# A change to a kernel

A Trainium2 kernel in raw Bass. Each change is traced through the code before it is run; then its result is given, and at the end why.

## The inputs

From the reference program:

~~~python
kernel_name = 'mk_seq_preln_d2_jaxref_r8_2a11ef'
~~~

The reference program's inputs, by name, type and shape:

~~~text
L0_attn_x: float32 [1, 1024, 256]
L0_attn_Wq: float32 [256, 256]
L0_attn_bq: float32 [256]
L0_attn_Wk: float32 [256, 256]
L0_attn_bk: float32 [256]
L0_attn_Wv: float32 [256, 256]
L0_attn_bv: float32 [256]
L0_attn_Wo: float32 [256, 256]
L0_attn_bo: float32 [256]
L0_ffn_wq_gate: int32 [704, 256]
L0_ffn_s_gate: float32 [704]
L0_ffn_wq_up: int32 [704, 256]
L0_ffn_s_up: float32 [704]
L0_ffn_wq_down: int32 [256, 704]
L0_ffn_s_down: float32 [256]
L1_attn_Wq: float32 [256, 256]
L1_attn_Wk: float32 [256, 256]
L1_attn_Wv: float32 [256, 256]
L1_attn_Wo: float32 [256, 256]
L1_ffn_gate_w: float32 [256, 768]
L1_ffn_up_w: float32 [256, 768]
L1_ffn_down_w: float32 [768, 256]
L1_ffn_gate_scale: float32 [768]
L1_ffn_up_scale: float32 [768]
L1_ffn_down_scale: float32 [256]
~~~

## The kernel

This version passes the check below. Parts that the changes do not touch are left out, as marked.

~~~python
from contextlib import ExitStack
import numpy as np
import concourse.bass as bass
from concourse import mybir
P = 128
T, C = 1024, 256
NH, HD = 16, 16
HID0, HID1 = 704, 768
NT = T // P
CH = 512
NC = T // CH
CJ = C // P
G = 4
NG = NH // G
TPC = CH // P
LAYERS = 2
HT = 6
STRIP = 32
NEG = -3.0e38
EPS = 1e-5
COL_BV = 0
COL_S0 = COL_BV + CJ
COL_SD0 = COL_S0 + 2 * HT
COL_S1 = COL_SD0 + CJ
N_COLS = COL_S1 + 2 * HT
ZERO_POINT = 128.0
SCALE = float(HD) ** -0.5
TWO_ONES = float(np.array([0x3F803F80], np.uint32).view(np.float32)[0])
F32, BF16, FP16, I32 = mybir.dt.float32, mybir.dt.bfloat16, mybir.dt.float16, mybir.dt.int32
ALU = mybir.AluOpType
ACT = mybir.ActivationFunctionType
AX_X = mybir.AxisListType.X
Q_PARTS = (0, 0, 0, 1, 1, 2)
K_PARTS = (2, 0, 1, 0, 1, 0)
QK_ROWS = len(Q_PARTS) * HD
ALIBI_ROWS = (3, 0)
MAX_ROWS = 2
X_PIECES = (slice(0, 2), slice(2, TPC), slice(TPC, NT))
TAIL_GAP = 32
K_MAX = [QK_ROWS + a for a in ALIBI_ROWS]
K_EXP = [k + MAX_ROWS for k in K_MAX]
def qk_job(n):
    return n // 2 % CJ, n // (2 * CJ), n % 2
N_QK = CJ * NC * 2
def hid_rows(layer, ht):
    return min(P, (HID0, HID1)[layer] - ht * P)
FFN_C = (1, 0)
TURN_ORDER = [t for c in FFN_C for t in range(TPC * c, TPC * (c + 1))]
TURNS_BEHIND = (2, 3)
DOWN_ORDER = ((4, 5, 0, 1, 2, 3, 6, 7), (4, 5, 6, 7, 0, 1, 2, 3))
LN_PAIRS = ((0, 1, 2, 3), (2, 3, 0, 1), (2, 0, 1, 3), (2, 3, 0, 1))
XN_BASE = (0, NT, NT + TPC, 2 * NT + TPC)
E_BANK = {"on": 5, "turn": 6, "wo": 4}
E_STEPS = {(1, 1): [("on", 4)], (2, 0): [("turn", 4)], (2, 1): [("on", 5)], (2, 2): [("wo", 4)],
           (3, 0): [("turn", 5)], (3, 1): [("on", 6)], (3, 2): [("wo", 5), ("turn", 6)],
           (4, 2): [("on", 7), ("wo", 6), ("turn", 7), ("wo", 7)]}
E_JOBS = [job for at in sorted(E_STEPS) for job in E_STEPS[at]]
E_ON_ACT = [("turn", 6), ("turn", 7)]
E_ON_DVE = [job for job in E_JOBS if job not in E_ON_ACT]
def ring_a_jobs():
    jobs = []
    for L in range(LAYERS):
# ... lines 63 to 66 left out
        if L == 0:
            jobs.append(("cols",))
        jobs += [("v", L, t) for t in range(NT)]
        if L == 0:
            jobs += [(w, k) for w in ("gateT", "upT", "downT") for k in range(HT // 2)]
            jobs += [("w1T", m) for m in range(4)]
        gates = [("gate", L, c, ht) for c in FFN_C for ht in range(HT)]
        turns = [("ffnT", L, t) for t in TURN_ORDER] if L == 0 else []
        jobs += [("onT", L, t) for t in range(TPC - 1)] + turns[0:TPC] + [("onT", L, TPC - 1)]
        jobs += gates[0:TURNS_BEHIND[L]] + turns[TPC:] + gates[TURNS_BEHIND[L]:]
    return jobs
def ring_b_jobs():
    jobs = []
    for L in range(LAYERS):
        jobs += [("qk", L, n) for n in range(N_QK)]
        if L == 0:
            jobs.append(("bias",))
        ups = [("up", L, c, ht) for c in FFN_C for ht in range(HT)]
        turns = [("ffnT", L, t) for t in TURN_ORDER] if L == 1 else []
        for t in range(TPC + 2):
            if t < TPC:
                jobs.append(("on", L, t))
            if t >= 2:
                jobs.append(("wo", L, t - 2))
# ... lines 91 to 95 left out
A_AT = {job: n for n, job in enumerate(ring_a_jobs())}
B_AT = {job: n for n, job in enumerate(ring_b_jobs())}
def max_items(c):
    items = []
    if c > 0:
        items += [(qt, 0, (h,), 0, CH * c) for qt in range(TPC) for h in range(G)]
    for qt in reversed(range(TPC)):
        keys = P * (qt + 1)
        per = CH // keys
        items += [(qt, 1, tuple(range(h, h + per)), CH * c, keys) for h in range(0, G, per)]
    return items
CGS = [(0, 0), (1, 0), (2, 0), (0, 1), (1, 1), (2, 1), (3, 1), (3, 0)]
N_CG = len(CGS)
M_BANKS = 3
T_LAG = 2
TURN_AHEAD = 5
FIRST_HALF_AFTER = 6
QK_FIRST = 2
WARM = 26
COLS_BEFORE = 4
V_FIRST = (5, 2)
FIRST_TURN_AHEAD = 7
FFN0_AFTER = 2
W1_AFTER = 4
FIRST_MAX_BEFORE = (N_QK, 6)
PV_LAG = 1
# ... lines 122 to 133 left out
    def upto(n):
        nonlocal done
        while done < min(n, len(entries)):
            order.append(entries[done])
            done += 1
    turned = {e[1]: n + 1 for n, e in enumerate(entries) if e[0] == "turn"}
    def wide(s):
        cg, kt = exp_steps()[s]
        return (CH - max(kt * P - CGS[cg][1] * CH, 0)) / CH
# ... lines 143 to 147 left out
    def pace(w):
        here = max(y for x, y in needed if x <= w)
        for x0, y0 in needed:
            for x1, y1 in needed:
                if x0 <= w < x1:
                    here = max(here, y0 + (y1 - y0) * (w - x0) / (x1 - x0))
        return int(here)
    last = len(exp_steps()) - TPC
    def early(s, place):
        order.extend(("early",) + job for job in E_STEPS.get((s - last, place), []))
# ... lines 158 to 175 left out
def exp_steps():
    return [(cg, kt) for cg in range(N_CG) for kt in range(TPC * (CGS[cg][1] + 1))]
STEPS = exp_steps()
ORDER = attention_order()
N_MAX = sum(e[0] in ("max", "turn") for e in ORDER)
LAST_STEP = {cg: max(s for s, x in enumerate(STEPS) if x[0] == cg) for cg in range(N_CG)}
def step_span(s):
    cg, kt = STEPS[s]
    g, c = CGS[cg]
    return g, c, kt, max(kt * P - c * CH, 0), kt * P >= c * CH
STEEP = [h for h in range(NH) if (P - 1) * 2.0 ** (-0.5 * (h + 1)) > 80.0]
TRI = [s for s in range(len(STEPS)) if step_span(s)[4]]
TRI_AT = {s: n for n, s in enumerate(TRI)}
N_TRI = len(TRI)
# ... lines 190 to 204 left out
def two_layer_kernel(nc, a, out, tail):
    with ExitStack() as ctx:
        def sb(name, shape, dt):
            return ctx.enter_context(nc.sbuf_tensor(name, shape, dt))
        def sem(name):
            return ctx.enter_context(nc.semaphore(name))
        ps = ctx.enter_context(nc.psum_tensor("ps", [P, 8, CH], F32))
        x = sb("x", [P, NT, C], F32)
        xn = sb("xn", [P, NT, C], F32)
        xnT = sb("xnT", [P, CJ, T], F32)
# ... lines 215 to 239 left out
        s1 = cols[:, COL_S1:COL_S1 + 2 * HT].rearrange("p (m k) -> p m k", m=2)
# ... lines 241 to 245 left out
        def half_words(words):
            return words.bitcast(BF16).rearrange("p (r q) -> p r q", r=3)
# ... lines 248 to 251 left out
        d0 = flat[:, 2 * HT * C:2 * HT * C + CJ * HID0].rearrange("p (j i) -> p j i", j=CJ)
        gu0T = sb("gu0T", [P, 2, CJ, HID0], F32)
        d0T = sb("d0T", [P, HT, C], F32)
# ... lines 255 to 268 left out
        ident = sb("ident", [P, P], F32)
# ... lines 270 to 274 left out
        fT = q_flat.bitcast(F32)[:, 0:HT * T].rearrange("p (k t) -> p k t", k=HT)
        f3 = [q_flat[:, n * HT * T:(n + 1) * HT * T].rearrange("p (k t) -> p k t", k=HT) for n in range(2)] + [kS[:, 0:HT]]
        f_whole, f_rest = prob[:, :, 0], prob[:, :, 1]
        y = prob[:, :, 2, 0:C]
        sg = rest
# ... lines 280 to 290 left out
        a_full, a_free = sem("a_full"), sem("a_free")
        b_full, b_free = sem("b_full"), sem("b_free")
# ... lines 293 to 298 left out
        e_full, e_free, e_turned = sem("e_full"), sem("e_free"), sem("e_turned")
# ... lines 300 to 312 left out
        f_done = sem("f_done")
# ... lines 314 to 320 left out
        N_STEP = len(STEPS)
        def e_made(L, kind, t):
            return L * len(E_JOBS) + E_JOBS.index((kind, t)) + 1
        def e_left(engine, L, kind, t):
            if (kind, t) in E_ON_ACT:
                engine.wait_ge(e_turned, L * len(E_ON_ACT) + E_ON_ACT.index((kind, t)) + 1)
            else:
                engine.wait_ge(e_free, L * len(E_ON_DVE) + E_ON_DVE.index((kind, t)) + 1)
        def attn_w(L, m):
            if L == 0:
                return w0p[:, m] if m < 2 else w0[:, m]
            return w1T[:, m]
        def hidden_span(n):
            return slice(FFN_C[n // HT] * CH, (FFN_C[n // HT] + 1) * CH)
        def by_dim(row):
            return row.rearrange("p (m h d) -> p m d h", m=CJ, d=HD)
        def dim_first(row):
            return row.rearrange("p (m d h) -> p m d h", m=CJ, d=HD)
# ... lines 339 to 357 left out
            def spread(L, k):
                mt, c, w = qk_job(k)
                heads = slice(mt * NH // CJ, (mt + 1) * NH // CJ)
                for part, done in enumerate((hi_done, mid_done, lo_done)):
                    sp.wait_ge(done, L * N_QK + k + 1)
                    for r, stands in enumerate((Q_PARTS, K_PARTS)[w]):
                        if stands == part:
                            rows = slice(r, QK_ROWS, len(Q_PARTS))
                            dst = qS[rows, c, heads, :] if w == 0 else kS[rows, heads, c * CH:(c + 1) * CH]
                            sp.dma_start(dst, part_slots[k][:, part]).then_inc(stacked[k], 16)
            def spread_max(L, cg):
                g, c = CGS[cg]
                sp.wait_ge(mT_done, L * N_CG + cg + 1)
                sp.dma_start(qS[K_MAX[L]:K_EXP[L], c, g * G:(g + 1) * G, :], mT[:, cg % 2, :]).then_inc(m_stacked[cg % 2], 16)
# ... lines 372 to 399 left out
            def chain(ins):
                ins.then_inc(consts_step, 1)
                k[0] += 1
                pool.wait_ge(consts_step, k[0])
# ... lines 404 to 415 left out
            def round_columns(w, top, dst, cols):
                chain(nc.gpsimd.tensor_scalar(top[:, cols], top[:, cols], 2.0 ** -6, 1.5 * 2.0 ** 20, ALU.max, ALU.mult))
                chain(nc.gpsimd.tensor_tensor(w[:, cols], w[:, cols], top[:, cols], ALU.add))
                chain(nc.gpsimd.tensor_tensor(w[:, cols], w[:, cols], top[:, cols], ALU.subtract))
                chain(nc.gpsimd.tensor_scalar(top[:, cols], w[:, cols], 0.55 * 2.0 ** 120, 0.0, ALU.mult, ALU.mult))
                return nc.gpsimd.tensor_tensor(dst[:, cols], w[:, cols], top[:, cols], ALU.add)
            def round_down(quarter):
                if quarter == 0:
                    pool.wait_ge(w8_exp, 3)
                wide = HT * C // NG
                ins = round_columns(w8_down[0], w8_down[1], d1[:, :, :].rearrange("p k i -> p (k i)"),
                                    slice(quarter * wide, (quarter + 1) * wide))
                if quarter == NG - 1:
                    ins.then_inc(w8_round, 1)
            def cut_triangles(L):
                for s in TRI:
                    g, c, kt, off, _ = step_span(s)
                    if L == 1 and c == NC - 1 and off == 0:
                        round_down(g)
                    n = L * N_STEP + s
                    for pair in range(G // 2):
                        pool.wait_ge(s_free, 2 * n + pair + 1)
                        square = prob[:, n % 3, 2 * pair:2 * pair + 2, off:off + P]
                        nc.gpsimd.affine_select(out=square, in_=square, compare_op=ALU.is_ge, fill=0.0, base=0,
                                                pattern=[[0, 2], [1, P]], channel_multiplier=-1).then_inc(tri_done, 1)
# ... lines 441 to 507 left out
        def _(pe):
            def take_a(job):
                n = A_AT[job]
                if n >= 4:
                    pe.wait_ge(a_free, n - 3)
                return ps[:, n % 4]
            def take_b(job):
                n = B_AT[job]
                if n >= 4:
                    pe.wait_ge(b_free, n - 3)
                return ps[:, 4 + n % 4]
            def projection_v(L, t):
                bank = take_a(("v", L, t))
                for j in range(CJ):
                    mmi = nc.tensor.matmul(bank[:, 0:C], xnT[:, j, t * P:(t + 1) * P], attn_w(L, 2)[:, j, :],
                                           start=j == 0, stop=j == CJ - 1)
                mmi.then_inc(a_full, 1)
            def ln_transposes(job, ln, half, L, take, full):
                for t in range(TPC * half, TPC * (half + 1)):
                    bank = take((job, L, t))
                    if ln % 2 and t >= TPC:
                        pe.wait_ge(xn_pool, ln // 2 * TPC + t - TPC + 1)
                    else:
                        pe.wait_ge(xn_done, XN_BASE[ln] + t + 1)
                    for j in range(CJ):
                        mmi = nc.tensor.transpose(bank[:, j * P:(j + 1) * P], xn[:, t, j * P:(j + 1) * P], ident[:])
                    mmi.then_inc(full, 1)
            def turn_w1(m):
                bank = take_a(("w1T", m))
                if m == 0:
                    pe.wait_ge(w1_in, 16 * 4)
                for jo in range(CJ):
                    for ji in range(CJ):
                        mmi = nc.tensor.transpose(bank[:, ji * C + jo * P:ji * C + (jo + 1) * P],
                                                  w1r[:, m, jo, ji * P:(ji + 1) * P], ident[:])
                mmi.then_inc(a_full, 1)
            def turn_gate_up(m, k):
                bank = take_a((("gateT", "upT")[m], k))
                pe.wait_ge(ffn0_w, m * HT + 2 * k + 2)
                for i in range(2):
                    r = hid_rows(0, 2 * k + i)
                    for j in range(CJ):
                        mmi = nc.tensor.transpose(bank[:, j * C + i * P:j * C + i * P + r],
                                                  g0[0:r, m, 2 * k + i, j * P:(j + 1) * P], ident[0:r, 0:r])
                mmi.then_inc(a_full, 1)
            def turn_down(k):
                bank = take_a(("downT", k))
                pe.wait_ge(ffn0_w, 2 * HT + CJ)
                for i in range(2):
                    r = hid_rows(0, 2 * k + i)
                    for j in range(CJ):
                        mmi = nc.tensor.transpose(bank[0:r, i * C + j * P:i * C + (j + 1) * P],
                                                  d0[:, j, (2 * k + i) * P:(2 * k + i) * P + r], ident[:])
                mmi.then_inc(a_full, 1)
            def side_job(L, n):
                if n < NT:
                    projection_v(L, n)
                elif L == 0 and n < NT + HT:
                    turn_gate_up((n - NT) // (HT // 2), (n - NT) % (HT // 2))
                elif L == 0 and n < NT + HT + HT // 2:
                    turn_down(n - NT - HT)
                elif L == 0 and n < NT + HT + HT // 2 + 4:
                    turn_w1(n - NT - HT - HT // 2)
# ... lines 571 to 660 left out
            def query_major(bank, t):
                for g in range(NG):
                    mmi = nc.tensor.transpose(bank[:, g * P:(g + 1) * P], oT[:, g, t * P:(t + 1) * P], ident[:])
                return mmi
            def dim_major(bank, t):
                for j in range(CJ):
                    mmi = nc.tensor.transpose(bank[:, j * P:(j + 1) * P], xn[:, t, j * P:(j + 1) * P], ident[:])
                return mmi
            def times_wo(L, bank, t):
                for j in range(CJ):
                    mmi = nc.tensor.matmul(bank[:, 0:C], onT[:, t % 2, j], attn_w(L, 3)[:, j, :], start=j == 0, stop=j == CJ - 1)
                return mmi
            def early_job(L, kind, t):
                bank = ps[:, E_BANK[kind]]
                if t > TPC:
# ... lines 676 to 682 left out
                    e_left(pe, L, "on", t)
                    mmi = dim_major(bank, t)
                else:
                    e_left(pe, L, "turn", t)
                    mmi = times_wo(L, bank, t)
                mmi.then_inc(e_full, 1)
            def out_projection(L):
                pe.wait_ge(o_taken, (L + 1) * N_CG)
                pe.wait_ge(s_free, 2 * (L + 1) * N_STEP)
                for t in range(TPC + 2):
                    if t < TPC:
                        bank = take_b(("on", L, t))
                        if t == 0:
                            e_left(pe, L, "on", NT - 1)
                        if t == 1:
                            e_left(pe, L, "turn", NT - 1)
                        query_major(bank, t).then_inc(b_full, 1)
                    if 1 <= t <= TPC:
                        bank = take_a(("onT", L, t - 1))
                        pe.wait_ge(b_free, B_AT["on", L, t - 1] + 1)
                        dim_major(bank, t - 1).then_inc(a_full, 1)
                    if t >= 2:
                        bank = take_b(("wo", L, t - 2))
                        if t == 2:
                            e_left(pe, L, "wo", NT - 1)
                        pe.wait_ge(a_free, A_AT["onT", L, t - 2] + 1)
                        times_wo(L, bank, t - 2).then_inc(b_full, 1)
                    if t == TPC - 1:
                        ln_transposes("ffnT", 2 * L + 1, FFN_C[0], L, *((take_a, a_full) if L == 0 else (take_b, b_full)))
            def ffn(L):
                ring = (take_a, a_full) if L == 0 else (take_b, b_full)
                if L == 1:
                    pe.wait_ge(w8_round, 2)
                for c in FFN_C:
                    for ht in range(HT):
                        if (c, ht) == (FFN_C[0], TURNS_BEHIND[L]):
                            ln_transposes("ffnT", 2 * L + 1, FFN_C[1], L, *ring)
                        r = hid_rows(L, ht)
                        for m, (name, take, full) in enumerate((("gate", take_a, a_full), ("up", take_b, b_full))):
                            bank = take((name, L, c, ht))
                            if L == 0 and ht == 0:
                                pe.wait_ge(a_free, A_AT["ffnT", L, (c + 1) * TPC - 1] + 1)
                            if L == 1 and ht == 0:
                                pe.wait_ge(b_free, B_AT["ffnT", L, (c + 1) * TPC - 1] + 1)
                            if L == 0:
                                for j in range(CJ):
                                    mmi = nc.tensor.matmul(bank[0:r, :], gu0T[:, m, j, ht * P:ht * P + r],
                                                           xnT[:, j, c * CH:(c + 1) * CH], start=j == 0, stop=j == CJ - 1)
                            else:
                                for j in range(CJ):
                                    for s in range(2):
                                        mmi = nc.tensor.matmul(bank[:, :], gu1[:, m, j, ht * P:(ht + 1) * P],
                                                               xhl[:, j, s, c * CH:(c + 1) * CH],
                                                               start=j + s == 0, stop=j == CJ - 1 and s == 1)
                            mmi.then_inc(full, 1)
                for n, t in enumerate(DOWN_ORDER[L]):
                    bank = take_b(("down", L, t))
                    chunk = FFN_C.index(t // TPC)
                    if L == 0:
                        pe.wait_ge(f_done, (chunk + 1) * HT)
                        for ht in range(HT):
                            r = hid_rows(0, ht)
                            mmi = nc.tensor.matmul(bank[:, 0:C], fT[0:r, ht, t * P:(t + 1) * P], d0T[0:r, ht, :],
                                                   start=ht == 0, stop=ht == HT - 1)
                    else:
                        if n == 0:
                            pe.wait_ge(w8_round, 3)
                        for s, done in enumerate((f_hi, f_mid, f_lo)):
                            pe.wait_ge(done, (chunk + 1) * HT)
                            for ht in range(HT):
                                mmi = nc.tensor.matmul(bank[:, 0:C], f3[s][:, ht, t * P:(t + 1) * P], d1[:, ht, :],
                                                       start=s + ht == 0, stop=s == 2 and ht == HT - 1)
                    mmi.then_inc(b_full, 1)
            def turn_bqk():
                bank = take_a(("bqk_cols",))
                pe.wait_ge(bqk_turned, 1)
                nc.tensor.transpose(bank[:, 0:2 * CJ], bqk_dims, ident[0:2 * CJ, 0:2 * CJ]).then_inc(a_full, 1)
            def turn_cols():
                bank = take_a(("cols",))
                pe.wait_ge(rows_in, 16 * 8)
                nc.tensor.transpose(bank[:, 0:N_COLS], col_rows[:], ident[0:N_COLS, 0:N_COLS]).then_inc(a_full, 1)
            pe.wait_ge(consts, 1)
            turn_bqk()
# ... lines 766 to 805 left out
        def _(act):
# ... lines 807 to 810 left out
            def bank_a(job):
                n = A_AT[job]
                act.wait_ge(a_full, n + 1)
                return ps[:, n % 4]
            def drain_transposed(job, L, tiles=range(NT)):
                for t in tiles:
                    bank = bank_a((job, L, t))
                    nc.scalar.copy(xnT[:, :, t * P:(t + 1) * P], bank[:, 0:C].rearrange("p (j t) -> p j t", j=CJ)).then_inc(a_free, 1)
            def qk_parts(L):
                def middle(m):
                    act.wait_ge(b_free, B_AT["qk", L, m] + 1)
                    nc.scalar.copy(part_slots[m][:, 1], rest[:, m % 2]).then_inc(mid_done, 1)
# ... lines 823 to 839 left out
            def turn_w0(m):
                act.wait_ge(w0_in[m], 16)
                for j in range(CJ):
                    nc.scalar.copy(dim_first(w0p[:, m, j]), by_dim(w0[:, m, j])).then_inc(w0_turned, 1)
            act.wait_ge(b0_in, 16 * 2)
            nc.scalar.copy(bqk_dims.rearrange("r (d h) -> r d h", d=HD), bqk_rows[:, :].rearrange("r (h d) -> r d h", d=HD)).then_inc(bqk_turned, 1)
            bank = bank_a(("bqk_cols",))
            nc.scalar.copy(bqk[:, :, :].rearrange("p w j -> p (w j)"), bank[:, 0:2 * CJ]).then_inc(a_free, 1)
            turn_w0(0)
            for L in range(LAYERS):
                drain_transposed("xnT", L, range(TPC))
                if L == 0:
                    turn_w0(1)
                    act.wait_ge(a_free, A_AT[("bqk_cols",)] + 1)
                qk_parts(L)
                if L == 0:
                    act.wait_ge(ones_v, 1)
                for t in range(NT):
                    bank = bank_a(("v", L, t))
                    nc.scalar.copy(v1[:, t, :, 0:HD], bank[:, 0:C].rearrange("p (h d) -> p h d", h=NH)).then_inc(a_free, 1)
                if L == 0:
                    for m, name in enumerate(("gateT", "upT")):
                        for k in range(HT // 2):
                            bank = bank_a((name, k))
                            w = hid_rows(0, 2 * k) + hid_rows(0, 2 * k + 1)
                            nc.scalar.copy(gu0T[:, m, :, 2 * k * P:2 * k * P + w],
                                           bank.rearrange("p (j o) -> p j o", j=CJ)[:, :, 0:w]).then_inc(a_free, 1)
                    for k in range(HT // 2):
                        bank = bank_a(("downT", k))
                        r = hid_rows(0, 2 * k + 1)
                        if r == P:
                            nc.scalar.copy(d0T[:, 2 * k:2 * k + 2].rearrange("p k o -> p (k o)"), bank).then_inc(a_free, 1)
                        else:
                            nc.scalar.copy(d0T[:, 2 * k], bank[:, 0:C])
                            nc.scalar.copy(d0T[0:r, 2 * k + 1], bank[0:r, C:2 * C]).then_inc(a_free, 1)
                    for m in range(4):
                        bank = bank_a(("w1T", m))
                        if m < 2:
                            for j in range(CJ):
                                ins = nc.scalar.copy(dim_first(w1T[:, m, j]), by_dim(bank[:, j * C:(j + 1) * C]))
                            ins.then_inc(a_free, 1)
                        else:
                            nc.scalar.copy(w1T[:, m].rearrange("p j o -> p (j o)"), bank).then_inc(a_free, 1)
                nc.scalar.activation(warm[:], nhalf[:, 0:1], ACT.Exp)
                def take_o(s):
                    cg = STEPS[s][0]
                    if s == LAST_STEP[cg]:
                        if L == 1 and cg == 0:
                            act.wait_ge(w8_round, 2)
                        act.wait_ge(pv_done, L * N_STEP + s + 1)
                        g, c = CGS[cg]
                        nc.scalar.copy(oT[:, g, c * CH:(c + 1) * CH], ps[:, 7]).then_inc(o_taken, 1)
                for s in range(N_STEP):
                    off = step_span(s)[3]
                    n = L * N_STEP + s
                    if n >= 3:
                        act.wait_ge(pv_done, n - 2)
                    if s == 2:
                        for k in (4, 5):
                            act.wait_ge(stacked[k], 16 * len(Q_PARTS) * (L + 1))
                    for pair in range(G // 2):
                        m = 2 * n + pair
                        act.wait_ge(s_full, m + 1)
                        nc.scalar.activation(prob[:, n % 3, 2 * pair:2 * pair + 2, off:CH],
                                             ps[:, 2 * (m % 2):2 * (m % 2) + 2, off:CH], ACT.Exp, scale=SCALE).then_inc(s_free, 1)
                    if s >= PV_LAG:
                        take_o(s - PV_LAG)
                for s in range(N_STEP - PV_LAG, N_STEP):
                    take_o(s)
                for kind, t in E_ON_ACT:
                    act.wait_ge(e_full, e_made(L, kind, t))
                    nc.scalar.copy(onT[:, t % 2].rearrange("p j q -> p (j q)"), ps[:, E_BANK[kind], 0:C]).then_inc(e_turned, 1)
                nc.scalar.activation(warm[:], nhalf[:, 0:1], ACT.Silu)
                def transposed_half(half):
                    tiles = range(TPC * half, TPC * (half + 1))
                    if L == 0:
                        drain_transposed("ffnT", L, tiles)
                        return
                    for t in tiles:
                        job = B_AT["ffnT", L, t]
                        act.wait_ge(b_full, job + 1)
                        nc.scalar.copy(xhl[:, :, 0, t * P:(t + 1) * P],
                                       ps[:, 4 + job % 4, 0:C].rearrange("p (j t) -> p j t", j=CJ)).then_inc(fx_hi, 1)
                def hidden_hi(n):
                    if n >= 0:
                        act.wait_ge(f_done, NC * HT + n + 1)
                        nc.scalar.copy(f3[0][:, n % HT, hidden_span(n)], f_whole[:, n % 3]).then_inc(f_hi, 1)
                def hidden_mid(n):
                    if n >= 0:
                        act.wait_ge(f_left, n + 1)
                        nc.scalar.copy(f3[1][:, n % HT, hidden_span(n)], f_rest[:, n % 3]).then_inc(f_mid, 1)
                for t in range(TPC):
                    if t == TPC - 1:
                        transposed_half(FFN_C[0])
                    bank = bank_a(("onT", L, t))
                    if t >= 2:
                        act.wait_ge(b_full, B_AT["wo", L, t - 2] + 1)
                    else:
                        act.wait_ge(e_full, e_made(L, "wo", NT - 2 + t))
                    nc.scalar.copy(onT[:, t % 2].rearrange("p j q -> p (j q)"), bank[:, 0:C]).then_inc(a_free, 1)
                if L == 1:
                    act.wait_ge(ffn1s_in, 16)
                for i, c in enumerate(FFN_C):
                    for ht in range(HT):
                        if (i, ht) == (0, TURNS_BEHIND[L]):
                            transposed_half(FFN_C[1])
                        r = hid_rows(L, ht)
                        n = (L * NC + i) * HT + ht
                        bank = bank_a(("gate", L, c, ht))
                        if n >= 2:
                            act.wait_ge(f_done, n - 1)
                        scale = 1.0 if L == 0 else s1[:, 0, ht:ht + 1]
                        nc.scalar.activation(sg[0:r, n % 2], bank[0:r], ACT.Silu, scale=scale).then_inc(a_free, 1)
                        if L == 1:
                            hidden_hi(i * HT + ht - 1)
                            hidden_mid(i * HT + ht - 2)
                if L == 1:
                    hidden_hi(NC * HT - 1)
                    hidden_mid(NC * HT - 2)
                    hidden_mid(NC * HT - 1)
        @block.vector
        def _(dve):
            k = [0]
            def chain(ins):
                ins.then_inc(dve_step, 1)
                k[0] += 1
            def settle():
                dve.wait_ge(dve_step, k[0])
            def bank_b(job):
                n = B_AT[job]
                dve.wait_ge(b_full, n + 1)
                return ps[:, 4 + n % 4]
            def ln_stats(t):
                chain(nc.vector.bn_stats(stats[:, t], x[:, t]))
                settle()
                ins = nc.vector.bn_aggr(mv[:, t], stats[:, t])
                if t % 2 == 1:
                    ins.then_inc(stats_done, 1)
            def ln_normalise(ln, half):
                for t in range(TPC * half, TPC * (half + 1)):
                    if t % 2 == 0:
                        dve.wait_ge(rstd_done, ln * NT // 2 + LN_PAIRS[ln].index(t // 2) + 1)
                        dve.wait_ge(stats_done, ln * NT // 2 + LN_PAIRS[ln].index(t // 2) + 1)
                    nc.vector.tensor_scalar(xn[:, t], x[:, t], mv[:, t, 0:1], rstd[:, t:t + 1],
                                            ALU.subtract, ALU.mult).then_inc(xn_done, 1)
            def round_w8(n):
                dve.wait_ge(w8_in, 16 * (n + 1))
                if n:
                    dve.wait_ge(w8_round, n)
                w, top = (w8, w8m) if n < 2 else w8_down
                nc.vector.tensor_scalar(top.bitcast(I32), w.bitcast(I32), 0x7F800000, None, ALU.bitwise_and).then_inc(w8_exp, 1)
            def add_to_x(job, L, t):
                bank = bank_b((job, L, t))
                ins = nc.vector.tensor_tensor(x[:, t], bank[:, 0:C], x[:, t], ALU.add)
                return ins
# ... lines 995 to 1041 left out
            for L in range(LAYERS):
# ... lines 1043 to 1066 left out
                def divide(bank, t):
                    bank = bank.rearrange("p (h d) -> p h d", h=NH)
                    chain(nc.vector.reciprocal(rec[:, t % 2].unsqueeze(2), bank[:, :, HD:HD + 1]))
                    settle()
                    return nc.vector.tensor_tensor(xn[:, t].rearrange("p (h d) -> p h d", h=NH), bank[:, :, 0:HD],
                                                   rec[:, t % 2].unsqueeze(2).to_broadcast([P, NH, HD]), ALU.mult)
                def transposed_half(half):
                    for t in range(TPC * half, TPC * (half + 1)):
                        bank = bank_b(("ffnT", L, t))[:, 0:C].rearrange("p (j t) -> p j t", j=CJ)
                        dve.wait_ge(fx_hi, TURN_ORDER.index(t) + 1)
                        nc.vector.tensor_tensor(xhl[:, :, 1, t * P:(t + 1) * P], bank, xhl[:, :, 0, t * P:(t + 1) * P],
                                                ALU.subtract).then_inc(b_free, 1)
                def hidden_left(n):
                    if n >= 0:
                        dve.wait_ge(f_hi, n + 1)
                        if n >= 3:
                            dve.wait_ge(f_lo, n - 2)
                        nc.vector.tensor_tensor(f_rest[:, n % 3], f_whole[:, n % 3], f3[0][:, n % HT, hidden_span(n)],
                                                ALU.subtract).then_inc(f_left, 1)
                if L == 0:
                    dve.wait_ge(x_biased, NT)
                for kind, t in E_ON_DVE:
                    dve.wait_ge(e_full, e_made(L, kind, t))
                    bank = ps[:, E_BANK[kind]]
                    if kind == "on":
                        divide(bank, t).then_inc(e_free, 1)
                    elif kind == "turn":
                        nc.vector.tensor_copy(onT[:, t % 2].rearrange("p j q -> p (j q)"), bank[:, 0:C]).then_inc(e_free, 1)
                    else:
                        nc.vector.tensor_tensor(x[:, t], bank[:, 0:C], x[:, t], ALU.add).then_inc(e_free, 1)
                        e_left(dve, L, kind, t)
                        ln_stats(t)
                for t in range(TPC + 2):
                    if t < TPC:
                        divide(bank_b(("on", L, t)), t).then_inc(b_free, 1)
                    if t >= 2:
                        add_to_x("wo", L, t - 2).then_inc(b_free, 1)
                        dve.wait_ge(b_free, B_AT["wo", L, t - 2] + 1)
                        ln_stats(t - 2)
                    if L == 1 and t == TPC - 1:
                        transposed_half(FFN_C[0])
                for i, c in enumerate(FFN_C):
                    for ht in range(HT):
                        if L == 0 and ht == 2:
                            round_w8(i)
                        if (i, ht) == (0, 1):
                            ln_normalise(2 * L + 1, FFN_C[1])
                        if L == 1 and (i, ht) == (0, TURNS_BEHIND[L]):
                            transposed_half(FFN_C[1])
                        r = hid_rows(L, ht)
                        n = (L * NC + i) * HT + ht
                        bank = bank_b(("up", L, c, ht))
                        dve.wait_ge(a_free, A_AT["gate", L, c, ht] + 1)
                        if L == 0:
                            ins = nc.vector.tensor_tensor(fT[0:r, ht, c * CH:(c + 1) * CH], bank[0:r], sg[0:r, n % 2], ALU.mult)
                        else:
                            k1 = n - NC * HT
                            if k1 >= 3:
                                dve.wait_ge(f_hi, k1 - 2)
                                dve.wait_ge(f_left, k1 - 2)
                            ins = nc.vector.scalar_tensor_tensor(f_whole[:, k1 % 3], bank[0:r], s1[:, 1, ht:ht + 1], sg[:, n % 2],
                                                                 ALU.mult, ALU.mult)
                        ins.then_inc(f_done, 1)
                        dve.wait_ge(f_done, n + 1)
                        nc.vector.engine_nop().then_inc(b_free, 1)
                        if L == 1:
                            hidden_left(k1 - 1)
                if L == 1:
                    hidden_left(NC * HT - 1)
                for n, t in enumerate(DOWN_ORDER[L]):
                    if L == 0:
                        add_to_x("down", L, t).then_inc(b_free, 1)
                        dve.wait_ge(b_free, B_AT["down", L, t] + 1)
                        ln_stats(t)
                        if n == FIRST_HALF_AFTER:
# ... lines 1142 to 1144 left out
                    else:
                        bank = bank_b(("down", L, t))
                        nc.vector.tensor_tensor(y[:, n % 3], bank[:, 0:C], sd1[:], ALU.mult).then_inc(y_done, 1)
                        dve.wait_ge(y_done, n + 1)
                        nc.vector.tensor_tensor(x[:, t], y[:, n % 3], x[:, t], ALU.add).then_inc(x_final, 1)
                        if n < NT - 4:
                            nc.vector.engine_nop().then_inc(b_free, 1)
_INS = ["L0_attn_x", "L0_attn_Wq", "L0_attn_bq", "L0_attn_Wk", "L0_attn_bk", "L0_attn_Wv", "L0_attn_bv", "L0_attn_Wo",
        "L0_attn_bo", "L0_ffn_wq_gate", "L0_ffn_s_gate", "L0_ffn_wq_up", "L0_ffn_s_up", "L0_ffn_wq_down",
        "L0_ffn_s_down", "L1_attn_Wq", "L1_attn_Wk", "L1_attn_Wv", "L1_attn_Wo", "L1_ffn_gate_w", "L1_ffn_up_w",
        "L1_ffn_down_w", "L1_ffn_gate_scale", "L1_ffn_up_scale", "L1_ffn_down_scale"]
def kernel(**inputs):
# ... lines 1157 to 1160 left out
    for name in _INS:
        arr = np.ascontiguousarray(inputs[name])
        arrays[f"in_{name}"] = arr
        aps[name] = nc.dram_tensor(f"in_{name}", arr.shape, mybir.dt.from_np(arr.dtype), kind="ExternalInput").ap()
    arrays["alibi_tail"] = alibi_tail()
    tail = nc.dram_tensor("alibi_tail", arrays["alibi_tail"].shape, BF16, kind="ExternalInput").ap()
    out = nc.dram_tensor("out", (1, T, C), F32, kind="ExternalOutput").ap()
# ... lines 1168 to 1171 left out
~~~

## The check

Each version is built for the chip and then run in the instruction-level simulator with its race detector on. The run must end, and the outputs must be finite and agree with the reference within bounds. A version can fail by a data race, a semaphore race, a deadlock, NaN or inf, wrong values, a read of memory that it has not written, or a refusal by the build. The simulator fills memory that was never written with NaN and refuses most reads of bytes that still belong to an earlier tile.

## Change 1, to the kernel above

~~~diff
--- before.py
+++ after.py
@@ -42,6 +42,9 @@
 def qk_job(n):
     return n // 2 % CJ, n // (2 * CJ), n % 2
 N_QK = CJ * NC * 2
+WHOLE = (HID0 // P, HID1 // P)
+HID_REST = HID0 - WHOLE[0] * P
+F_BASE = (0, NC * WHOLE[0] + 1)
 def hid_rows(layer, ht):
     return min(P, (HID0, HID1)[layer] - ht * P)
 FFN_C = (1, 0)
@@ -70,7 +73,9 @@
         if L == 0:
             jobs += [(w, k) for w in ("gateT", "upT", "downT") for k in range(HT // 2)]
             jobs += [("w1T", m) for m in range(4)]
-        gates = [("gate", L, c, ht) for c in FFN_C for ht in range(HT)]
+        gates = [("gate", L, c, ht) for c in FFN_C for ht in range(WHOLE[L])]
+        if L == 0:
+            gates.append(("gate", L, NC, WHOLE[L]))
         turns = [("ffnT", L, t) for t in TURN_ORDER] if L == 0 else []
         jobs += [("onT", L, t) for t in range(TPC - 1)] + turns[0:TPC] + [("onT", L, TPC - 1)]
         jobs += gates[0:TURNS_BEHIND[L]] + turns[TPC:] + gates[TURNS_BEHIND[L]:]
@@ -81,7 +86,9 @@
         jobs += [("qk", L, n) for n in range(N_QK)]
         if L == 0:
             jobs.append(("bias",))
-        ups = [("up", L, c, ht) for c in FFN_C for ht in range(HT)]
+        ups = [("up", L, c, ht) for c in FFN_C for ht in range(WHOLE[L])]
+        if L == 0:
+            ups.append(("up", L, NC, WHOLE[L]))
         turns = [("ffnT", L, t) for t in TURN_ORDER] if L == 1 else []
         for t in range(TPC + 2):
             if t < TPC:
@@ -556,8 +563,10 @@
                 for i in range(2):
                     r = hid_rows(0, 2 * k + i)
                     for j in range(CJ):
-                        mmi = nc.tensor.transpose(bank[0:r, i * C + j * P:i * C + (j + 1) * P],
-                                                  d0[:, j, (2 * k + i) * P:(2 * k + i) * P + r], ident[:])
+                        span = bank[:, i * C + j * P:i * C + (j + 1) * P]
+                        if r < P:
+                            nc.tensor.transpose(span, d0[:, j, HID0 - P:HID0], ident[:])
+                        mmi = nc.tensor.transpose(span[0:r], d0[:, j, (2 * k + i) * P:(2 * k + i) * P + r], ident[:])
                 mmi.then_inc(a_full, 1)
             def side_job(L, n):
                 if n < NT:
@@ -686,16 +695,18 @@
                     e_left(pe, L, "turn", t)
                     mmi = times_wo(L, bank, t)
                 mmi.then_inc(e_full, 1)
+            def behind_early(L, job):
+                for kind, bank in E_BANK.items():
+                    if bank == 4 + B_AT[job] % 4:
+                        e_left(pe, L, kind, NT - 1)
             def out_projection(L):
                 pe.wait_ge(o_taken, (L + 1) * N_CG)
                 pe.wait_ge(s_free, 2 * (L + 1) * N_STEP)
                 for t in range(TPC + 2):
                     if t < TPC:
                         bank = take_b(("on", L, t))
-                        if t == 0:
-                            e_left(pe, L, "on", NT - 1)
-                        if t == 1:
-                            e_left(pe, L, "turn", NT - 1)
+                        if t < 3:
+                            behind_early(L, ("on", L, t))
                         query_major(bank, t).then_inc(b_full, 1)
                     if 1 <= t <= TPC:
                         bank = take_a(("onT", L, t - 1))
@@ -704,7 +715,7 @@
                     if t >= 2:
                         bank = take_b(("wo", L, t - 2))
                         if t == 2:
-                            e_left(pe, L, "wo", NT - 1)
+                            behind_early(L, ("wo", L, 0))
                         pe.wait_ge(a_free, A_AT["onT", L, t - 2] + 1)
                         times_wo(L, bank, t - 2).then_inc(b_full, 1)
                     if t == TPC - 1:
@@ -714,10 +725,9 @@
                 if L == 1:
                     pe.wait_ge(w8_round, 2)
                 for c in FFN_C:
-                    for ht in range(HT):
+                    for ht in range(WHOLE[L]):
                         if (c, ht) == (FFN_C[0], TURNS_BEHIND[L]):
                             ln_transposes("ffnT", 2 * L + 1, FFN_C[1], L, *ring)
-                        r = hid_rows(L, ht)
                         for m, (name, take, full) in enumerate((("gate", take_a, a_full), ("up", take_b, b_full))):
                             bank = take((name, L, c, ht))
                             if L == 0 and ht == 0:
@@ -726,7 +736,7 @@
                                 pe.wait_ge(b_free, B_AT["ffnT", L, (c + 1) * TPC - 1] + 1)
                             if L == 0:
                                 for j in range(CJ):
-                                    mmi = nc.tensor.matmul(bank[0:r, :], gu0T[:, m, j, ht * P:ht * P + r],
+                                    mmi = nc.tensor.matmul(bank[:, :], gu0T[:, m, j, ht * P:(ht + 1) * P],
                                                            xnT[:, j, c * CH:(c + 1) * CH], start=j == 0, stop=j == CJ - 1)
                             else:
                                 for j in range(CJ):
@@ -735,15 +745,25 @@
                                                                xhl[:, j, s, c * CH:(c + 1) * CH],
                                                                start=j + s == 0, stop=j == CJ - 1 and s == 1)
                             mmi.then_inc(full, 1)
+                if L == 0:
+                    for m, (name, take, full) in enumerate((("gate", take_a, a_full), ("up", take_b, b_full))):
+                        bank = take((name, L, NC, WHOLE[L]))
+                        for j in range(CJ):
+                            for c in range(NC):
+                                mmi = nc.tensor.matmul(bank[c * HID_REST:(c + 1) * HID_REST, :], gu0T[:, m, j, HID0 - HID_REST:HID0],
+                                                       xnT[:, j, c * CH:(c + 1) * CH], start=j == 0, stop=j == CJ - 1)
+                        mmi.then_inc(full, 1)
                 for n, t in enumerate(DOWN_ORDER[L]):
                     bank = take_b(("down", L, t))
                     chunk = FFN_C.index(t // TPC)
                     if L == 0:
-                        pe.wait_ge(f_done, (chunk + 1) * HT)
-                        for ht in range(HT):
-                            r = hid_rows(0, ht)
-                            mmi = nc.tensor.matmul(bank[:, 0:C], fT[0:r, ht, t * P:(t + 1) * P], d0T[0:r, ht, :],
-                                                   start=ht == 0, stop=ht == HT - 1)
+                        pe.wait_ge(f_done, (chunk + 1) * WHOLE[0])
+                        for ht in range(WHOLE[0]):
+                            nc.tensor.matmul(bank[:, 0:C], fT[:, ht, t * P:(t + 1) * P], d0T[:, ht, :], start=ht == 0, stop=False)
+                        pe.wait_ge(f_done, F_BASE[1])
+                        half = slice(t // TPC * HID_REST, (t // TPC + 1) * HID_REST)
+                        mmi = nc.tensor.matmul(bank[:, 0:C], fT[half, WHOLE[0], t % TPC * P:(t % TPC + 1) * P], d0T[half, WHOLE[0], :],
+                                               start=False, stop=True)
                     else:
                         if n == 0:
                             pe.wait_ge(w8_round, 3)
@@ -866,12 +886,7 @@
                                            bank.rearrange("p (j o) -> p j o", j=CJ)[:, :, 0:w]).then_inc(a_free, 1)
                     for k in range(HT // 2):
                         bank = bank_a(("downT", k))
-                        r = hid_rows(0, 2 * k + 1)
-                        if r == P:
-                            nc.scalar.copy(d0T[:, 2 * k:2 * k + 2].rearrange("p k o -> p (k o)"), bank).then_inc(a_free, 1)
-                        else:
-                            nc.scalar.copy(d0T[:, 2 * k], bank[:, 0:C])
-                            nc.scalar.copy(d0T[0:r, 2 * k + 1], bank[0:r, C:2 * C]).then_inc(a_free, 1)
+                        nc.scalar.copy(d0T[:, 2 * k:2 * k + 2].rearrange("p k o -> p (k o)"), bank).then_inc(a_free, 1)
                     for m in range(4):
                         bank = bank_a(("w1T", m))
                         if m < 2:
@@ -922,7 +937,7 @@
                                        ps[:, 4 + job % 4, 0:C].rearrange("p (j t) -> p j t", j=CJ)).then_inc(fx_hi, 1)
                 def hidden_hi(n):
                     if n >= 0:
-                        act.wait_ge(f_done, NC * HT + n + 1)
+                        act.wait_ge(f_done, F_BASE[1] + n + 1)
                         nc.scalar.copy(f3[0][:, n % HT, hidden_span(n)], f_whole[:, n % 3]).then_inc(f_hi, 1)
                 def hidden_mid(n):
                     if n >= 0:
@@ -940,20 +955,24 @@
                 if L == 1:
                     act.wait_ge(ffn1s_in, 16)
                 for i, c in enumerate(FFN_C):
-                    for ht in range(HT):
+                    for ht in range(WHOLE[L]):
                         if (i, ht) == (0, TURNS_BEHIND[L]):
                             transposed_half(FFN_C[1])
-                        r = hid_rows(L, ht)
-                        n = (L * NC + i) * HT + ht
+                        n = F_BASE[L] + i * WHOLE[L] + ht
                         bank = bank_a(("gate", L, c, ht))
                         if n >= 2:
                             act.wait_ge(f_done, n - 1)
                         scale = 1.0 if L == 0 else s1[:, 0, ht:ht + 1]
-                        nc.scalar.activation(sg[0:r, n % 2], bank[0:r], ACT.Silu, scale=scale).then_inc(a_free, 1)
+                        nc.scalar.activation(sg[:, n % 2], bank, ACT.Silu, scale=scale).then_inc(a_free, 1)
                         if L == 1:
                             hidden_hi(i * HT + ht - 1)
                             hidden_mid(i * HT + ht - 2)
-                if L == 1:
+                if L == 0:
+                    n = F_BASE[1] - 1
+                    bank = bank_a(("gate", L, NC, WHOLE[L]))
+                    act.wait_ge(f_done, n - 1)
+                    nc.scalar.activation(sg[:, n % 2], bank, ACT.Silu).then_inc(a_free, 1)
+                else:
                     hidden_hi(NC * HT - 1)
                     hidden_mid(NC * HT - 2)
                     hidden_mid(NC * HT - 1)
@@ -1106,32 +1125,38 @@
                     if L == 1 and t == TPC - 1:
                         transposed_half(FFN_C[0])
                 for i, c in enumerate(FFN_C):
-                    for ht in range(HT):
+                    for ht in range(WHOLE[L]):
                         if L == 0 and ht == 2:
                             round_w8(i)
                         if (i, ht) == (0, 1):
                             ln_normalise(2 * L + 1, FFN_C[1])
                         if L == 1 and (i, ht) == (0, TURNS_BEHIND[L]):
                             transposed_half(FFN_C[1])
-                        r = hid_rows(L, ht)
-                        n = (L * NC + i) * HT + ht
+                        n = F_BASE[L] + i * WHOLE[L] + ht
                         bank = bank_b(("up", L, c, ht))
                         dve.wait_ge(a_free, A_AT["gate", L, c, ht] + 1)
                         if L == 0:
-                            ins = nc.vector.tensor_tensor(fT[0:r, ht, c * CH:(c + 1) * CH], bank[0:r], sg[0:r, n % 2], ALU.mult)
+                            ins = nc.vector.tensor_tensor(fT[:, ht, c * CH:(c + 1) * CH], bank, sg[:, n % 2], ALU.mult)
                         else:
-                            k1 = n - NC * HT
+                            k1 = n - F_BASE[1]
                             if k1 >= 3:
                                 dve.wait_ge(f_hi, k1 - 2)
                                 dve.wait_ge(f_left, k1 - 2)
-                            ins = nc.vector.scalar_tensor_tensor(f_whole[:, k1 % 3], bank[0:r], s1[:, 1, ht:ht + 1], sg[:, n % 2],
+                            ins = nc.vector.scalar_tensor_tensor(f_whole[:, k1 % 3], bank, s1[:, 1, ht:ht + 1], sg[:, n % 2],
                                                                  ALU.mult, ALU.mult)
                         ins.then_inc(f_done, 1)
                         dve.wait_ge(f_done, n + 1)
                         nc.vector.engine_nop().then_inc(b_free, 1)
                         if L == 1:
                             hidden_left(k1 - 1)
-                if L == 1:
+                if L == 0:
+                    n = F_BASE[1] - 1
+                    bank = bank_b(("up", L, NC, WHOLE[L]))
+                    dve.wait_ge(a_free, A_AT["gate", L, NC, WHOLE[L]] + 1)
+                    nc.vector.tensor_tensor(fT[:, WHOLE[L], 0:CH], bank, sg[:, n % 2], ALU.mult).then_inc(f_done, 1)
+                    dve.wait_ge(f_done, n + 1)
+                    nc.vector.engine_nop().then_inc(b_free, 1)
+                else:
                     hidden_left(NC * HT - 1)
                 for n, t in enumerate(DOWN_ORDER[L]):
                     if L == 0:
~~~

### Trace

**Step 1, the hunks in order.**
- Constants: `WHOLE = (5, 6)`, `HID_REST = 704 - 640 = 64`, `F_BASE = (0, 11)`.
- `ring_a_jobs` / `ring_b_jobs`: layer 0 has 10 whole gate/up jobs plus `("gate"/"up", 0, 2, 5)`; 11 instead of 12. Layer 1 keeps 12.
- `turn_down`: one extra 128-column transpose per j for the short tile.
- `behind_early`: chooses the `e_left` wait by bank, for `on` 0..2 and `wo` 0.
- PE `ffn`: whole tiles, then a packed rest tile with chunk 0 on partitions 0-63 and chunk 1 on 64-127; the down products read halves of `fT` and `d0T`.
- ACT: one `downT` copy of the whole bank, `hidden_hi` base 11, new `n`, packed Silu.
- DVE: new `n`, `k1 = n - 11`, packed product into `fT[:, 5, 0:512]`.

**Step 2, `turn_down`.** For k=2, i=1, r=64. `d0[:, j, HID0 - P:HID0]` is columns 576..703, so rows 64..127 of `span` receive hidden 640..703. Then `span[0:r]` is overwritten from columns 640..703. Both halves hold the same 64 weights. Both instructions are on PE, and the Trainium skill (TensorE) states that matmuls start and complete in program order, so `mmi.then_inc(a_full, 1)` covers both. Source and output both have 128 rows, and the existing `pe.wait_ge(ffn0_w, 2 * HT + CJ)` stands in front. All 512 columns by 128 rows of the bank are written, so the undivided ACT copy reads no unwritten PSUM. The copy fills `d0T[:, 4:6]`, within `[P, HT, C]`.

**Step 3, ring order.** In ring A, `gates[0:2]`, then `turns[4:]`, then `gates[2:]` puts the rest gate last in layer 0. PE issues it after both chunk loops. ACT takes it after its loops. DVE takes the rest up before the down jobs, as PE does. The key with c = NC = 2 collides with no other. The lines that place `ups` and the down jobs are left out, but the list variable is the same and its last entry is the rest.

**Step 4, accumulation in the rest bank.** The order is j=0: c=0, c=1; then j=1: c=0, c=1. Does the second `start` clear the first group's bits? Outputs are partitions 0-63 (quadrants 0, 1) and 64-127 (quadrants 2, 3). The PSUM page of the Trainium skill says `first_mm` clears the bank only on the quadrants written, and that groups in different quadrants are independent. So j=1 adds in both halves. Output start 64 is a legal column tile. `gu0T[:, m, j, 640:704]` comes from the k=2 copy, where w = 128 + 64 and columns 512..703 are filled.

**Step 5, xnT.** The rest reads both chunks. The waits at `ht == 0` for c=1 and c=0 cover `ffnT` tiles 4..7 and 0..3, and both came earlier on PE. The next writer, `drain_transposed` of layer 1, waits for `a_full` of transposes issued later in PE order.

**Step 6, `sg` and `f_done`.** Layer 0 has n=0..9; n=0 and 1 do not wait, n=5 waits for 4, n=9 for 8. The rest is n=10: ACT waits for 9, so n=8, the earlier user of slot 0, has been read. DVE waits for the gate's `a_free`, multiplies, and raises the count to 11. Layer 1 starts at n=11, slot 1, waiting for 10, meaning n=9 is finished. The last is n=22 and waits for 21. `hidden_hi(k)` waits for 12+k, exactly the increment of k1=k. `k1` runs 0..11, so `k1 % 3` and the `f_hi`, `f_left` waits are unchanged.

**Step 7, down in layer 0.** For t=4, chunk is 0: PE waits for 5, accumulates five tiles, then waits for 11. `half` is 64..127, token columns 0..127 of tile 5. For t=0 the wait is 10, then 11, with half 0..63. For t=7, half is 64..127, columns 384..511. Both operands start at the same row, 64 or 0, with K=64. Can the row tile collide with the preceding full-array product in the same bank? That product occupies all the rows, including those of the half, so it is not a disjoint row tile; the next product goes to another bank. `stop=False` then `start=False, stop=True` adds onto set bits. No cycle exists: DVE reaches f_done 11 before asking for a down bank.

**Step 8, newly written bytes of `fT`.** Rows 64..127 of tile 5 were not written before. They alias qS rows. In layer 1 `spread` rewrites rows 0..95, and `spread_max` writes `K_MAX[1]:K_EXP[1]` = 96..97. No layer 0 ALiBi row is needed there, since `ALIBI_ROWS[1]` is 0. Layer 0 readers are PE products ahead of the `b_full` on which DVE acts.

**Step 9, bank shift in ring B.** Visible layer 0 counts are 8 qk, bias, 8 on/wo, 11 up and 8 down: 36, formerly 37. Layer 0: `on` 0 is job 9, bank 5; `on` 1 bank 6; `wo` 0 job 12, bank 4. `behind_early` gives the former waits. Layer 1: `on` 0 is job 44, bank 4, waits for `wo` 7; `on` 1 bank 5 waits for `on` 7; `on` 2, job 46, bank 6 waits for `turn` 7 through `e_turned`; `wo` 0, job 47, bank 7 needs only `o_taken`, already awaited. Each early bank is covered at its first reuse, and these early jobs stand ahead in the DVE and ACT code, so no wait is circular.

**Step 10, shift against the maxima.** In layer 1, qk jobs now occupy banks 4..7, 4..7, as in layer 0; formerly 5, 6, 7, 4, and so on. `FIRST_MAX_BEFORE` is 6 there, and qk 6 is now in bank 6. The waits between maxima and qk jobs are in omitted lines, so their order stays undecided and no fault is printed. The same holds for scores against ring A, whose layer 1 banks also move by one.

**Step 11, remaining operands.** DVE's packed product reads one PSUM and one SBUF operand on 128 partitions, which is legal. `round_w8` at ht==2 and the turns at ht==2 still occur with five trips.

**Step 12, forecast.** No printed line yields a fault. The riskiest new access is the packed pair of accumulations in one bank, closed by the disjoint quadrants of `bank[c * HID_REST:(c + 1) * HID_REST, :]`; the moved reuse of banks 4..6 is closed by `if bank == 4 + B_AT[job] % 4`. The remaining doubt is an omitted wait tied to old ring positions, which would be a data race. A pass is expected.

Verdict before the run: it passes the check (chance of passing: 75 in 100).

### Result

The version passed the check.

## Why change 1 passed

A near version failed with a data race:

~~~text
PsumBankConflict: PSUM bank conflict (core 0): DVE READ(ps) and the earlier PE WRITE(ps) both use PSUM bank 4, partitions 0-31, and nothing orders them: the earlier instruction is PE instruction #5432 and engine DVE is only synchronized with PE instructions through #5428.
Prior Instruction I-7109 :  PE Matmult out=[dt.float32@ps_set+2432:[[4096, 128], [1, 128]]] in=[dt.float32@ident_set:[[128, 128], [1, 128]], dt.float32@oT_set+3072:[[4096, 128], [1, 128]]] start_tensor_calc=True stop_tensor_calc=True is_transpose=True tile_size=(128, 128) tile_position=(0, 0)  update:S[b_full]++1
[cut]
~~~

From that version to this one:

~~~diff
--- before.py
+++ after.py
@@ -696,4 +696,8 @@
                     mmi = times_wo(L, bank, t)
                 mmi.then_inc(e_full, 1)
+            def behind_early(L, job):
+                for kind, bank in E_BANK.items():
+                    if bank == 4 + B_AT[job] % 4:
+                        e_left(pe, L, kind, NT - 1)
             def out_projection(L):
                 pe.wait_ge(o_taken, (L + 1) * N_CG)
@@ -702,8 +706,6 @@
                     if t < TPC:
                         bank = take_b(("on", L, t))
-                        if t == 0:
-                            e_left(pe, L, "on", NT - 1)
-                        if t == 1:
-                            e_left(pe, L, "turn", NT - 1)
+                        if t < 3:
+                            behind_early(L, ("on", L, t))
                         query_major(bank, t).then_inc(b_full, 1)
                     if 1 <= t <= TPC:
@@ -714,5 +716,5 @@
                         bank = take_b(("wo", L, t - 2))
                         if t == 2:
-                            e_left(pe, L, "wo", NT - 1)
+                            behind_early(L, ("wo", L, 0))
                         pe.wait_ge(a_free, A_AT["onT", L, t - 2] + 1)
                         times_wo(L, bank, t - 2).then_inc(b_full, 1)
~~~

The easiest place to break is the early banks in layer 1. The rest tile makes 11 up jobs in layer 0 instead of 12, so ring B moves by one. `("on", 1, 0)` becomes job 44 in bank 4, formerly job 45 in bank 5. Bank 4 is `E_BANK["wo"]`.

The near version still ran `e_left(pe, L, "on", NT - 1)` at t == 0. In layer 1 that waits for `e_free` 18, while `wo` 7 is the twentieth increment. The message fits: a PE transpose of `oT_set+3072` (g = 3, t = 0) writes `ps_set+2432`, which is bank 4, column 384, and updates `b_full`. DVE was ordered only through #5428, just before the four transposes ending at #5432. The DVE read is likely the `wo` 7 addition to `x`.

In this version `if bank == 4 + B_AT[job] % 4` chooses `wo` 7 for bank 4, `on` 7 for bank 5 and `turn` 7 for bank 6; the last is reached through `if t < 3`. `wo` 0 falls in bank 7, whose `oT` copies are awaited by `o_taken`. The former code was protected by its job numbers: `on` 0, `on` 1 and `wo` 0 fell in banks 5, 6 and 4 in both layers.

The deciding rule, from the message and the PSUM page: a DVE read and a PE write of one bank and quadrant must be ordered.

The trace in hindsight. The forecast was right. Step 9 decided it: 8 + 1 + 8 + 11 + 8 = 36 jobs, `on` 0 of layer 1 at 44 in bank 4, each early bank matched to its wait. The near message confirms bank 4. Step 12 ranked the packed accumulation as riskiest and the bank shift beside it; the shift is what broke the near version. 

Step 9 took the eight down jobs and the place of the ups from partly omitted ring lines; step 3 said so for the ups. Step 10 left the maxima and scores open, on omitted lines; the pass settles that for the checker only. Step 4 rests on the PSUM page for disjoint quadrants. Its behaviour on a chip is not run.

To carry over. When a change alters the number of jobs in a rotating PSUM ring, recompute the bank of every later job, and check that each wait hard-coded for a fixed-bank user still names the last reader of the bank now taken.
